# A change to a kernel

A Trainium2 kernel in raw Bass. Each change is traced through the code before it is run; then its result is given, and at the end why.

## The inputs

From the reference program:

~~~python
kernel_name = 'mk_gnn_resnorm_d4_gnn_r8_8b0f88'
~~~

The reference program's inputs, by name, type and shape:

~~~text
x: float32 [12500, 32]
src: int32 [212500]
dst: int32 [212500]
edge_attr_3: float32 [212500, 3]
L0_gnn_W1: float32 [32, 64]
L0_gnn_b1: float32 [64]
L0_gnn_W2: float32 [64, 64]
L0_gnn_b2: float32 [64]
L0_gnn_W3: float32 [64, 64]
L0_gnn_b3: float32 [64]
L0_gnn_W4: float32 [64, 32]
L0_gnn_b4: float32 [32]
L2_gnn_W1: float32 [64, 32, 32]
L2_gnn_R1: float32 [32, 32]
L2_gnn_b1: float32 [32]
L2_gnn_g1: float32 [32]
L2_gnn_be1: float32 [32]
L2_gnn_W2: float32 [64, 32, 32]
L2_gnn_R2: float32 [32, 32]
L2_gnn_b2: float32 [32]
L2_gnn_g2: float32 [32]
L2_gnn_be2: float32 [32]
L2_gnn_W3: float32 [64, 32, 32]
L2_gnn_R3: float32 [32, 32]
L2_gnn_b3: float32 [32]
L2_gnn_g3: float32 [32]
L2_gnn_be3: float32 [32]
L3_gnn_w: float32 [4, 32, 32]
L3_gnn_fc_w: float32 [1, 64]
L3_gnn_fc_b: float32 [1]
L3_gnn_bias: float32 [32]
~~~

## The kernel

This version passes the check below. Parts that the changes do not touch are left out, as marked.

~~~python
from contextlib import ExitStack
import concourse.bass as bass
from concourse import mybir
F32 = mybir.dt.float32
BF16 = mybir.dt.bfloat16
F16 = mybir.dt.float16
F8 = mybir.dt.float8e4
I32 = mybir.dt.int32
ALU = mybir.AluOpType
ACT = mybir.ActivationFunctionType
AX = mybir.AxisListType
DVE = mybir.EngineType.DVE
P = 128
N = 12500
C = 32
HID = 64
NT = -(-N // P)
NP = NT * P
LAST_ROWS = N - (NT - 1) * P
E = 212500
G = 16
TW = 12
GW = 144
SUB = 4
SUBS = G // SUB
AHEAD = 8
BASIS_AT = (0, 2, 4, 6)
ET = 1664
RING = 4
TURNS = ET // (RING * G)
# ... lines 31 to 33 left out
BN = BT * P
QT = P // C
QUADS = (0, BT - QT)
BLOCKS = NT // BT
RCH = ET // P
LINEAR = ["gin1", "gin2", "gcn1", "gcn2"]
LW = 12
KN = 5
KSTEP = 2
PAIR = 40
PN = PAIR * KN
# ... lines 45 to 50 stand in the diff
ROWB = NCH * HIS * PN
CHB = HIS * PN
NEAR_HALVES = {"gin1": 24, "gin2": 36, "gcn1": 22, "gcn2": 22}
DENSE = {p: ET - G * n for p, n in NEAR_HALVES.items()}
DENSE_NODES = {"gin1": 9800, "gin2": 8400, "gcn1": PAIRS * PN, "gcn2": PAIRS * PN}
UNIT = 2
UN = UNIT * PN
UNITS = {"gin1": DENSE_NODES["gin1"] // PN, "gin2": DENSE_NODES["gin2"] // UN, "gcn1": DENSE_NODES["gcn1"] // UN,
         "gcn2": DENSE_NODES["gcn2"] // UN}
CUT = 48
SEEN = max(DENSE.values()) + CUT
# ... lines 62 to 64 left out
DENSE_FROM = 3
# ... lines 66 to 75 left out
HEADS = 4
SCAL = 2 * HEADS
# ... lines 78 to 82 left out
DIST = 14
PAIR_RING = 8
# ... lines 85 to 90 stand in the diff
def chunk_halves(q):
    return STARTS[q] // G, SIZES[q] // G, sum(SIZES[:q]) // G
def near_halves(p):
    return NEAR_HALVES.get(p, HALVES)
class Signal:
    WAY = ["close"]
    def __init__(self, sem, plan, lead=0, wide=None):
        self.sem, self.lead = sem, lead
# ... lines 99 to 106 left out
    def plan(self):
        return self.plans[self.WAY[0]]
    def events(self, phase):
# ... lines 110 to 115 stand in the diff
    with ctx:
        def sb(name, shape, dt=F32):
            return ctx.enter_context(nc.sbuf_tensor(name, shape, dt))
        def sem(name):
            return ctx.enter_context(nc.semaphore(name))
# ... lines 121 to 127 left out
        TABLE = {"gin1": x, "gin2": tab_h, "gcn1": tabs["gcn1"], "gcn2": tabs["gcn2"], "sp1": tabs["sp1"],
# ... lines 129 to 132 left out
        SPLINE = ["sp1", "sp2", "sp3"]
# ... lines 134 to 136 left out
        nodes = sb("nodes", [P, SCAL * ET])
# ... lines 138 to 146 left out
        xn = sb("xn", [P, NT, C])
        xc_flat = sb("xc", [P, NT * C])
# ... lines 149 to 153 left out
        code = xc_flat[:, 0:KCOLS * P]
# ... lines 155 to 161 left out
        pairs_at = KC + ET + DIST
        pairs = nodes[:, pairs_at:pairs_at + PAIR_RING * ET // 2].bitcast(BF16).rearrange("p (d e) -> p d e", d=PAIR_RING)
        grid_at = SCAL * ET - KCOLS * 2 * P
# ... lines 165 to 177 stand in the diff
        lo_oh = nodes[:, code_at:code_at + SUB * P].bitcast(BF16).rearrange("p (s t n) -> p s t n", s=2, n=P)
        code_at += SUB * P
        code_iota = nodes[:, code_at:code_at + KC // 2].bitcast(F16)
# ... lines 181 to 199 left out
        work = sb("work", [P, 11144])
        at = [0]
        def carve(words):
            at[0] += words
            assert at[0] <= 11144
            return work[:, at[0] - words:at[0]]
# ... lines 206 to 213 left out
        at[0] = fork
        mom = carve(2 * K12 * (GW + TW)).rearrange("p (h k n) -> p h k n", h=2, k=K12)
        vb = carve(AHEAD * K12 * TW).rearrange("p (s k j) -> p s k j", s=AHEAD, k=K12)
        at[0] = fork
        oh_half = carve(2 * G * GW).rearrange("p (h t j) -> p h t j", h=2, j=GW)
        uh = carve(SUBS * SUB * P).rearrange("p (s t n) -> p s t n", s=SUBS, n=P)
        at[0] = RING * G * L3ROW
# ... lines 221 to 224 left out
        at[0] = RING * G * HID
        oh_rows = carve(2 * G * WIN).rearrange("p (h t j) -> p h t j", h=2, j=WIN)
        at[0] = RING * G * HID
# ... lines 228 to 230 left out
        at[0] = near_fork + 11 * P
        parts3g = carve(NT * 3 * C // 2).bitcast(BF16).rearrange("p (t c) -> p t c", c=3 * C)
        at[0] = 3 * G * (C + 4)
# ... lines 234 to 239 stand in the diff
        xt = carve(2 * BN).rearrange("p (h n) -> p h n", h=2)
        stn = carve(2 * BT * C).rearrange("p (h t c) -> p h t c", h=2, c=C)
        sq = carve(NT * C).rearrange("p (t c) -> p t c", c=C)
# ... lines 243 to 245 left out
        at[0] = 0
        cst = [carve(ET) for _ in range(2)]
# ... lines 248 to 257 stand in the diff
        cuts = sb("cuts", [P, len(LINEAR) - 1, CUT], BF16)
        crowd = sb("crowd", [P, 1])
# ... lines 260 to 268 left out
        ident = sb("ident", [P, P])
        ident4 = sb("ident4", [P, C])
        ident_b = sb("ident_b", [P, P], BF16)
# ... lines 272 to 315 left out
        ps = ctx.enter_context(nc.psum_tensor("ps", [P, 8, 512], F32))
# ... lines 317 to 328 left out
        sums_ready = Signal(sem("sums_ready"), {**near_subs, "apply": chunked * SUBS}, lead=RING * SUBS, wide=every)
        added = Signal(sem("added"), {p: SUB * near_subs[p] for p in LINEAR}, lead=2 * SUB,
# ... lines 331 to 351 left out
        firsts_known = sem("firsts_known")
        dst_rows_in = sem("dst_rows_in")
        edges_known = sem("edges_known")
        edges_in = sem("edges_in")
# ... lines 356 to 361 stand in the diff
        counts_out = [sem("counts_out0"), sem("counts_out1")]
# ... lines 363 to 365 left out
        basis_made = Signal(sem("basis_made"), {p: halves for p in SPLINE}, wide={})
        hat_step = Signal(sem("hat_step"), {p: 3 * halves for p in SPLINE}, wide={})
# ... lines 368 to 377 left out
        gathered = {p: [sem(f"got_{p}{r}") for r in range(RING)] for p in TABLE if p not in SPLINE}
        quarter_in = [[sem(f"quarter_in{r}{s}") for s in range(SUBS)] for r in range(RING)]
# ... lines 380 to 388 left out
        pairs_in = sem("pairs_in")
        pairs_made = sem("pairs_made")
        pairs_summed = sem("pairs_summed")
        consts = sem("consts")
        loads = sem("loads")
        rw_clear = sem("rw_clear")
        xload = sem("xload")
# ... lines 396 to 434 left out
        def two_ways(eng, rest, counters=()):
# ... lines 436 to 447 left out
        def ring_uses(p, close, r):
            n = 0
            for q in PASSES[1 if close else 0:PASSES.index(p)]:
                ring = ring_of(q, close)
# ... lines 452 to 455 left out
        def moment_place(t):
            at_ = 256 * (t % 2)
# ... lines 458 to 462 left out
        def subs_after(p, c):
            total, chunks = near_halves(p) * SUBS, (UNITS[p] - 1) * NCH
            first, last = (max(n - NCH, 0) * total // chunks for n in (c, c + 1))
            return [divmod(m, SUBS) for m in range(first, last)]
        def dense_blocks(e):
            n = STEPS - DENSE_FROM
            return range(NT * (e - DENSE_FROM) // n, NT * (e - DENSE_FROM + 1) // n) if e >= DENSE_FROM else range(0)
        def hold(eng, name, s, value):
            eng.wait_ge(s, value)
# ... lines 472 to 478 stand in the diff
                    quarter_landed(eng, name, p, r, s, uses)
# ... lines 480 to 488 left out
        def flat(bank, n, rows_=P):
# ... lines 490 to 548 left out
            sp.dma_start(near_idx, src_tile[:, DENSE["gin1"]:ET]).then_inc(near_idx_in, 16)
# ... lines 550 to 553 left out
                        sp.wait_ge(evicted.sem, evicted.done("gin1", STEPS * j + (STEPS - 1)))
# ... lines 555 to 616 left out
                    sp.wait_ge(scal_copied.sem, scal_copied.done("collect", halves - 1))
# ... lines 618 to 629 left out
        def _(pool):
            pool.memset(rw[:, :, :], 0.0).then_inc(rw_clear, 1)
            pool.memset(ones[:, :], 1.0).then_inc(consts, 1)
            pool.memset(ident[:, :], 0.0).then_inc(consts, 1)
            pool.memset(real[:, :], 1.0).then_inc(consts, 1)
            pool.iota(iota_i[:, :], pattern=[[1, GW]], base=0, channel_multiplier=0).then_inc(consts, 1)
            pool.wait_ge(consts, 4)
            pool.affine_select(out=ident[:, :], in_=ident[:, :], compare_op=ALU.not_equal, fill=1.0, base=0,
                               pattern=[[-1, P]], channel_multiplier=1).then_inc(consts, 1)
            pool.affine_select(out=real[:, :], in_=real[:, :], compare_op=ALU.is_ge, fill=0.0,
                               base=LAST_ROWS - 1, pattern=[[0, 1]], channel_multiplier=-1).then_inc(consts, 1)
            pool.iota(group_i[:, :], pattern=[[KN * P, KCOLS]], base=0, channel_multiplier=KN).then_inc(consts, 1)
            pool.iota(code_i, pattern=[[1, KC]], base=0, channel_multiplier=0).then_inc(consts, 1)
# ... lines 643 to 661 stand in the diff
                if near and p != "gin1":
                    before = LINEAR[LINEAR.index(p) - 1]
# ... lines 664 to 675 left out
                def half(k, r, use, held):
                    if p in SPLINE:
                        hold(pool, "pool", u_ready.sem, u_ready.done(p, SUBS * (k - RING) + SUBS - 1))
                    elif p == "collect":
                        hold(pool, "pool", scal_copied.sem, scal_copied.done(p, k - RING))
                        hold(pool, "pool", rows_out[r], 16 * use)
                    else:
# ... lines 683 to 689 stand in the diff
                            place = held[:, k * G + t:k * G + t + 1]
                        pool.indirect_dma_start(
                            out=rows(p, r)[:, t, 0:ROW[p]], out_offset=None, in_=TABLE[p],
                            in_offset=bass.IndirectOffsetOnAxis(ap=place, axis=0),
# ... lines 694 to 703 stand in the diff
                    return
                with pool.Fori(0, turns) as i:
# ... lines 706 to 712 left out
        def _(pe):
# ... lines 714 to 770 left out
            def near_sums(p, k, h, s, row):
                g = SUBS * k + s
                bank, at_ = sums_place(p, s)
# ... lines 774 to 785 left out
                        pe.wait_ge(evicted.sem, evicted.done("gin1", step - 3))
                    nc.tensor.matmul(ps[:, 2 * ring + q, 0:KC], lo_oh[:, (b // SUB) % 2, (b + q) % SUB, :],
                                     code_oh[:, (b + q) % CODE_RING, :], start=True, stop=True).then_inc(built.sem, 1)
            def near_gin1(p):
                def dense(j, h, e):
                    blocks_ = dense_blocks(e)
                    if e == DENSE_FROM:
                        hold(pe, "pe", evicted.sem, evicted.done(p, STEPS * j + (STEPS - 1)))
                        hold(pe, "pe", unit_added.sem, unit_added.done(p, j - 2))
                        pe.sem_inc(asked_pe, 1)
                    for t in blocks_:
                        last = nc.tensor.matmul(ps[0:SPLIT1, 7, 256 * h:256 * h + PN], parts1[:, t, 0:SPLIT1],
                                                staged_counts[:, h, t * PN:(t + 1) * PN], start=(t == 0),
                                                stop=(t == NT - 1))
                    if e == STEPS - 1:
                        last.then_inc(pair_used.sem, 1)
# ... lines 802 to 809 stand in the diff
                            f = STEPS * x + e
                            build_counts(TURN_K * turn + KSTEP * f, KSTEP * f, 2 * STEPS * turn + f,
# ... lines 812 to 821 stand in the diff
            def piece_product(p, c, r, landed, sides, bank):
                hold(pe, "pe", piece_in[r], landed * 16)
                pe.sem_inc(asked_pe, 1)
                blocks_ = range(c * HIS, min((c + 1) * HIS, NT))
                for part, m in sides if c < NCH - 1 else sides[::-1]:
                    for t in blocks_:
                        hi = t - c * HIS
                        got = piece(r)[:, :, hi * PN:(hi + 1) * PN]
                        to = ps[0:m, bank, 0:UN].rearrange("p (g n) -> p g n", g=UNIT)
# ... lines 831 to 833 left out
            def near_pass(p):
                ring = ring_of(p, True)
                sides = [(high_mid, P), (low, HID)] if p == "gin2" else [(parts3g, 3 * C)]
                pe.wait_ge(parts_ready, LINEAR.index(p) + 1)
                for c in range(UNITS[p] * NCH):
                    (u, ch), r = divmod(c, NCH), c % PIECES
                    if ch == 0:
                        hold(pe, "pe", unit_added.sem, unit_added.done(p, u - 4))
                    piece_product(p, ch, r, c // PIECES + 1 + pieces_before(p, r), sides, u % 4)
# ... lines 843 to 849 stand in the diff
                def times_kernels(k, h, part):
                    if part == 0:
# ... lines 852 to 950 left out
            def node_phase(p, close):
# ... lines 952 to 964 left out
                for b in range(BLOCKS):
# ... lines 966 to 979 left out
                    for j in range(BT):
                        to = (lambda w: ps[:, 4 + b % 4, j * w:(j + 1) * w])
# ... lines 982 to 1006 left out
            pe.wait_ge(consts, 6)
            pe.wait_ge(xload, 16 * 4)
            for b in range(BLOCKS):
                pe.wait_ge(turned.sem, turned.done("x", b - 2))
                for j in range(BT):
                    last = nc.tensor.transpose(flat(2 * (b % 2), BN, C)[:, j * P:(j + 1) * P], xn[:, b * BT + j, :],
                                               ident[:, :])
# ... lines 1014 to 1038 stand in the diff
                for p in LINEAR[1:]:
                    (near_pass if close else edge_pass)(p)
# ... lines 1041 to 1064 left out
        def _(act):
# ... lines 1066 to 1076 left out
            def turn(name):
                with act.Fori(0, BLOCKS // 2) as i:
                    for h in range(2):
# ... lines 1080 to 1084 left out
                        else:
                            dst, src = acc[0:C, bass.ds(b * BN, BN)], flat(2 * h, BN, C)
                        nc.scalar.activation(dst, src, ACT.Copy).then_inc(turned.sem, 1)
            def hidden(p):
                bias = {"gin1": b1c, "gin2": b3c}[p]
                def relu(b):
                    bank = 0 if p == "gin1" else 2 * (b % 2)
# ... lines 1092 to 1109 left out
                        act.wait_ge(bas_ready.sem, bas_ready.done("gin1", k))
                        act.dma_start(basis_d[:, bass.ds(k * (G * BASIS), G * BASIS)],
                                      bas[:, h, :, :].rearrange("p t k -> p (t k)")).then_inc(bas_out[h], 16)
            def evict_counts():
                def turn_(turn):
                    for x in range(2):
                        out_ = staged_counts[:, x, 0:NT * PN].rearrange("p (m q w) -> p q m w", q=PAIR, w=KN)
# ... lines 1117 to 1122 stand in the diff
                            act.wait_ge(built.sem, built.done("gin1", TURN_K * turn + (KSTEP * f + KSTEP - 1)))
                            nc.scalar.activation(out_[:, KSTEP * e:KSTEP * (e + 1), :, :],
                                                 ps[:, 2 * ring:2 * ring + KSTEP, 0:KC].rearrange("p q (m w) -> p q m w", w=KN),
                                                 ACT.Copy, saturate=False).then_inc(evicted.sem, 1)
# ... lines 1127 to 1153 left out
            def collect():
                with act.Fori(0, TURNS) as i:
                    for r in range(RING):
                        k = RING * i + r
                        hold(act, "act", gathered["collect"][r], (i + 1) * (16 * G))
                        act.dma_start(edge_rows[:, bass.ds(k * (G * L3ROW), G * L3ROW)],
                                      rows("collect", r).rearrange("p t c -> p (t c)")).then_inc(rows_out[r], 16)
                        nc.scalar.activation(tilech[:, :, bass.ds(k * G, G)],
                                             rows("collect", r)[:, :, C:L3ROW].rearrange("p t c -> p c t"),
                                             ACT.Copy).then_inc(scal_copied.sem, 1)
# ... lines 1164 to 1170 stand in the diff
                        first, n, _ = chunk_halves(q)
                        if first <= k < first + n:
                            to = tile_of[q % 2][:, :, (k - first) * G:(k - first + 1) * G]
                            last = nc.scalar.activation(to, rows("collect", r)[:, :, C:L3ROW].rearrange("p t c -> p c t"), ACT.Copy)
                    last.then_inc(scal_copied.sem, 1)
                def rows_out_of_ps(q):
                    n = SIZES[q]
                    for c in range(SCAL):
                        hold(act, "act", rows_turned_ps, SCAL * q + c + 1)
                        nc.scalar.activation(row_of[:, c * MOST:c * MOST + n], ps[:, c % 4, 0:n], ACT.Copy).then_inc(rows_turned, 1)
# ... lines 1181 to 1194 left out
            def chunk_turns(name, n):
                with act.Fori(0, n // 2) as i:
                    for h in range(2):
                        c = 2 * i + h
                        hold(act, "act", cturn_ps.sem, cturn_ps.done(name, c))
                        src = flat(0, ET)
                        if name == "rows":
                            dst = big[:, bass.ds(c * ET, ET)]
                        else:
                            src = src.rearrange("p (r q) -> p r q", r=RCH)
# ... lines 1205 to 1207 left out
            act.dma_start(near_src[0:CHECKED, 0:ET], src_row[0:CHECKED, :]).then_inc(pairs_in, 16)
            act.dma_start(near_src[0:CHECKED, ET:ET + DIST],
                          rows_of_src[ET:ET * (CHECKED + 1)].rearrange("(p e) -> p e", e=ET)[:, 0:DIST]).then_inc(pairs_in, 16)
            act.wait_ge(ones_set, 1)
            nc.scalar.activation(warm[:, :], work[:, C:C + 1], ACT.Copy)
            act.wait_ge(consts, 9)
            for b in range(BLOCKS):
                act.wait_ge(turned_ps.sem, turned_ps.done("x", b))
                nc.scalar.activation(acc[0:C, b * BN:(b + 1) * BN], flat(2 * (b % 2), BN, C), ACT.Copy).then_inc(turned.sem, 1)
            act.wait_ge(rw_clear, 1)
            for dst, src in LOADS:
# ... lines 1219 to 1228 stand in the diff
                else:
                    store_basis()
# ... lines 1231 to 1262 left out
        def _(dve):
# ... lines 1264 to 1269 left out
            def link(ins):
                count[0] += 1
                ins.then_inc(chain, 1)
                dve.wait_ge(chain, count[0])
# ... lines 1274 to 1513 left out
            def add_near(p, k, s, q, first):
                m, g = acc_rows(p), SUBS * k + s
                bank, at_ = sums_place(p, s)
# ... lines 1517 to 1532 left out
            def near_gin1(p):
                def add_pair(j, h, n_added):
                    dve.wait_ge(added.sem, added.done(p, n_added - 1))
                    hold(dve, "dve", pair_used.sem, pair_used.done(p, j))
                    to = acc[0:SPLIT1, bass.ds(j * PN, PN)]
                    v.tensor_tensor(to, to, ps[0:SPLIT1, 7, 256 * h:256 * h + PN], ALU.add).then_inc(unit_added.sem, 1)
                def turn_(turn, k=None, y=0):
                    if k is not None:
# ... lines 1541 to 1547 stand in the diff
                            add_pair(2 * turn + (x - 2), x, G * k + 8 * x)
                        s, q = divmod(b - KSTEP * NEAR_AT[0] - CODE_RING, PAIR // 2)
                        if 0 <= s < SUBS and q < SUB:
                            if s % 2 == 0 and q == 0:
                                dve.wait_ge(unit_added.sem, unit_added.done(p, 2 * turn + (x - 2)))
# ... lines 1553 to 1558 stand in the diff
                    turn_(k + 1, k, k % 3)
                add_pair(UNITS[p] - 1, (UNITS[p] - 1) % 2, added.events(p))
            def near_pass(p):
                def add_unit(u, n_added):
                    m = P if p == "gin2" else 3 * C
                    dve.wait_ge(added.sem, added.done(p, n_added - 1))
                    hold(dve, "dve", piece_used.sem, piece_used.done(p, NCH * u + (NCH - 1)))
                    to = acc[0:m, u * UN:(u + 1) * UN]
                    v.tensor_tensor(to, to, ps[0:m, u % 4, 0:UN], ALU.add).then_inc(unit_added.sem, 1)
                    dve.wait_ge(unit_added.sem, unit_added.done(p, u))
                dve.wait_ge(acc_clear, BLOCKS * LINEAR.index(p))
                near_one_hots(p, 0, 0)
                n_added = 0
                for c in range(UNITS[p] * NCH):
# ... lines 1573 to 1575 left out
                    for k, s in subs_after(p, c):
# ... lines 1577 to 1580 left out
                        n_added += SUB
                        if s == 0:
# ... lines 1583 to 1593 stand in the diff
                    high, mid, lo = (parts3g[:, :, q * C:(q + 1) * C] for q in range(3))
                    left, src = xc[:, :, :], tb
                link(v.tensor_copy(high, src))
                link(v.tensor_tensor(left, src, high, ALU.subtract))
                link(v.tensor_copy(mid, left))
                link(v.tensor_tensor(lo, left, mid, ALU.subtract))
                dve.sem_inc(parts_ready, 1)
# ... lines 1601 to 1830 left out
            def table():
                link(v.tensor_copy(stat[:, 0:1], epsc[:, :]))
                dve.sem_inc(table_ready, PARTS)
# ... lines 1834 to 1861 stand in the diff
            link(v.memset(group_n[:, 0:1], float(NT // 2)))
            link(v.memset(group_n[:, 1:2], float((NT - 1) // 2)))
# ... lines 1864 to 1882 left out
            first = by_half(first_target.bitcast(I32))[:, :, 0:1].broadcast_to([P, ET // G, G])
            link(v.tensor_tensor(by_half(target), by_half(target.bitcast(I32)), first, ALU.subtract))
# ... lines 1885 to 1890 stand in the diff
            link(v.tensor_reduce(most_pairs[:, :], close_pairs[:, :], axis=AX.X, op=ALU.max))
            ask_pe(v.scalar_tensor_tensor(far[0:CHECKED, :], most_pairs[:, :], float(LW - MOST_CLOSE), far[0:CHECKED, :],
# ... lines 1893 to 1897 left out
            for p in LINEAR[:-1]:
                for t, off in ((DENSE[p], ALU.is_gt), (DENSE[p] + CUT, ALU.is_lt)):
                    link(v.tensor_scalar(far_i[:, :], base[:, t:t + 1], DENSE_NODES[p] - 0.5, None, off))
# ... lines 1901 to 1917 stand in the diff
            def rest(close):
                def aggregate(p):
# ... lines 1920 to 1924 left out
                    else:
# ... lines 1926 to 1935 stand in the diff
                    cut_off("gin1", ALU.add)
                    for h in range(2):
# ... lines 1938 to 1944 stand in the diff
                dve.wait_ge(loads, 16 * len(LOADS))
                node_phase("gin1", close)
                table()
                for which in range(2):
                    part = vtmp[:, which * HEADS:(which + 1) * HEADS, :]
# ... lines 1950 to 1954 left out
                dve.wait_ge(fm_done.sem, fm_done.done("gin1", BLOCKS - 1))
# ... lines 1956 to 2010 left out
                    dve.wait_ge(scal_copied.sem, scal_copied.done("collect", halves - 1))
# ... lines 2012 to 2029 left out
    x, src, dst, attr = (np.asarray(a) for a in (x, src, dst, edge_attr_3))
# ... lines 2031 to 2061 left out
~~~

## The check

Each version is built for the chip and then run in the instruction-level simulator with its race detector on. The run must end, and the outputs must be finite and agree with the reference within bounds. A version can fail by a data race, a semaphore race, a deadlock, NaN or inf, wrong values, a read of memory that it has not written, or a refusal by the build. The simulator fills memory that was never written with NaN and refuses most reads of bytes that still belong to an earlier tile.

## Change 1, to the kernel above

~~~diff
--- before.py
+++ after.py
@@ -45,6 +45,7 @@
 PAIRS = 50
 KT = PAIRS * PAIR
 KCOLS = KT // P + 1
+EARLY = 4
 KC = NT * KN
 NCH = 9
 HIS = 11
@@ -85,6 +86,8 @@
 MOST_CLOSE = 5
 CHECKED = -(-SEEN * P // ET)
 FAR_OFF = 1024.0
+TILES = -(-E // P)
+LATE = {q: (4 * q - 3, 4 * q - 2) for q in (1, 2, 3)}
 assert ET * P >= E and NT % BT == 0 and BLOCKS % 2 == 0 and ET % P == 0 and HALVES * G == ET
 def ring_of(p, close):
     return 3 if close and p == "gin1" else RING
@@ -110,6 +113,8 @@
         return self.plan[phase]
     def done(self, phase, k):
         return k + (self.bases[self.WAY[0]][phase] + self.lead + 1)
+def skipped(p, k, close):
+    return ET - TILES if close and k == near_halves(p) - 1 else 0
 def build(nc, x, src_tile, dst_tile, dst_base, half_base, src_row, dst_ext, attr_tile, gW1, gb1, gW2, gb2, gW3, gb3,
           gW4, gb4, sW, sR, sb_, sg, sbe, aw, fc_w, fc_b, abias, out):
     ctx = ExitStack()
@@ -165,13 +170,7 @@
         assert pairs_at + PAIR_RING * ET // 2 <= grid_at
         dst_rows = nodes[:, grid_at:grid_at + KCOLS * P].bitcast(I32).rearrange("p (c e) -> p c e", e=P)
         dst_less = nodes[:, grid_at + KCOLS * P:grid_at + 2 * KCOLS * P].rearrange("p (c e) -> p c e", e=P)
-        edge_src, edge_dst = (nodes[:, grid_at + q * KCOLS * P:grid_at + (q + 1) * KCOLS * P].bitcast(I32)
-                              .rearrange("p (c e) -> p c e", e=P) for q in range(2))
-        x_left = nodes[:, 0:NT * C].rearrange("p (t c) -> p t c", c=C)
-        rel = nodes[:, KC:KC + KCOLS * P].rearrange("p (c e) -> p c e", e=P)
-        grid_code, grid_lo = (nodes[:, NT * C + q * KCOLS * P:NT * C + (q + 1) * KCOLS * P]
-                              .rearrange("p (c e) -> p c e", e=P) for q in range(2))
-        assert KC + KCOLS * P <= NT * C and NT * C + 2 * KCOLS * P <= grid_at
+        x_left = nodes[:, ROWB // 4:ROWB // 4 + NT * C].rearrange("p (t c) -> p t c", c=C)
         code_at = ROWB // 2
         code_oh = nodes[:, code_at:code_at + CODE_RING * KC // 2].bitcast(BF16).rearrange("p (s n) -> p s n", s=CODE_RING)
         code_at += CODE_RING * KC // 2
@@ -234,6 +233,8 @@
         oh_near1 = carve(3 * G * LW).rearrange("p (h t j) -> p h t j", h=3, j=LW)
         parts1 = carve(NT * (SPLIT1 + 1) // 2).bitcast(BF16).rearrange("p (t c) -> p t c", c=SPLIT1 + 1)
         src_lo = carve(KCOLS * P)
+        late_at = at[0]
+        carve(2 * EARLY * P)
         at[0] = 0
         hid = carve(2 * BN).rearrange("p (h n) -> p h n", h=2)
         at[0] = max(at[0], RING * G * C)
@@ -248,10 +249,17 @@
         cont = cst[0]
         t1, pen_f, pen_b, pen_self = (carve(ET) for _ in range(4))
         target, first_target = pen_b, pen_self
-        setup_cols = [pen_f[:, SEEN + q * KCOLS:SEEN + (q + 1) * KCOLS] for q in range(7)]
+        setup_at = KCOLS * P + NEAR_HALVES["gin1"] * G
+        setup_cols = [xc_flat[:, setup_at + q * KCOLS:setup_at + (q + 1) * KCOLS] for q in range(7)]
         group_f, tiles_before, in_tile = setup_cols[0:3]
         group_i, tile_edge, first_edge, first_ext = (a.bitcast(I32) for a in setup_cols[3:7])
-        assert SEEN + 7 * KCOLS <= ET
+        setup_at += 7 * KCOLS
+        chunk_code = xc_flat[:, setup_at:setup_at + EARLY * P].rearrange("p (c e) -> p c e", e=P)
+        assert setup_at + EARLY * P <= NT * C
+        def chunk_edges(q):
+            first_at = RING * G * (C + 4) if q == 0 else late_at
+            return (work[:, first_at + j * EARLY * P:first_at + (j + 1) * EARLY * P].rearrange("p (c e) -> p c e", e=P)
+                    for j in range(2))
         whf = big[:, NP + WIN:NP + WIN + HEADS * C].rearrange("p (h c) -> p h c", c=C)
         fcr = big[:, NP + WIN + HEADS * C:NP + WIN + (HEADS + 2) * C].rearrange("p (s c) -> p s c", c=C)
         vtmp = carve(SCAL * C).rearrange("p (s c) -> p s c", c=C)
@@ -356,6 +364,8 @@
         grid_made = sem("grid_made")
         grid_turned_ps = sem("grid_turned_ps")
         grid_turned = sem("grid_turned")
+        late_turned_ps = sem("late_turned_ps")
+        late_turned = sem("late_turned")
         pairs_used = sem("pairs_used")
         parts_ready = sem("parts_ready")
         acc_clear = sem("acc_clear")
@@ -472,7 +482,10 @@
             if name == "pool":
                 eng.sem_inc(asked_pool, 1)
         def quarter_landed(eng, name, p, r, s, uses):
-            hold(eng, name, quarter_in[r][s], uses * (16 * SUB) + 16 * SUB * TURNS * SPLINE.index(p))
+            missed = 0
+            if Signal.WAY[0] == "close" and (r, s) == (RING - 1, SUBS - 1):
+                missed = 16 * (ET - TILES) * (SPLINE.index(p) + (1 if isinstance(uses, int) and uses == TURNS else 0))
+            hold(eng, name, quarter_in[r][s], uses * (16 * SUB) + (16 * SUB * TURNS * SPLINE.index(p) - missed))
         def half_landed(eng, name, p, r, uses):
             if p in SPLINE:
                 for s in range(SUBS):
@@ -643,19 +656,26 @@
             pool.memset(acc[:, :], 0.0).then_inc(consts, 1)
             single_src = src_row.rearrange("p e -> (p e)").rearrange("(e c) -> e c", c=1)
             single_dst = dst_ext.rearrange("(e c) -> e c", c=1)
+            def rows_of_tiles(c0, c1):
+                for c in range(c0, c1):
+                    pool.indirect_dma_start(
+                        out=dst_rows[:, c, :], out_offset=None, in_=single_dst,
+                        in_offset=bass.IndirectOffsetOnAxis(ap=tile_edge[:, c:c + 1], axis=0),
+                    ).then_inc(dst_rows_in, 16)
+            def edges_of_chunk(q):
+                to_src, to_dst = chunk_edges(q)
+                for c in range(EARLY):
+                    for to, single, at_ in ((to_src, single_src, first_edge), (to_dst, single_dst, first_ext)):
+                        pool.indirect_dma_start(
+                            out=to[:, c, :].bitcast(I32), out_offset=None, in_=single,
+                            in_offset=bass.IndirectOffsetOnAxis(ap=at_[:, q * EARLY + c:q * EARLY + c + 1], axis=0),
+                        ).then_inc(edges_in, 16)
             hold(pool, "pool", firsts_known, 1)
-            for c in range(KCOLS):
-                pool.indirect_dma_start(
-                    out=dst_rows[:, c, :], out_offset=None, in_=single_dst,
-                    in_offset=bass.IndirectOffsetOnAxis(ap=tile_edge[:, c:c + 1], axis=0),
-                ).then_inc(dst_rows_in, 16)
-            hold(pool, "pool", edges_known, 2)
-            for c in range(KCOLS):
-                for to, single, at_ in ((edge_src, single_src, first_edge), (edge_dst, single_dst, first_ext)):
-                    pool.indirect_dma_start(
-                        out=to[:, c, :], out_offset=None, in_=single,
-                        in_offset=bass.IndirectOffsetOnAxis(ap=at_[:, c:c + 1], axis=0),
-                    ).then_inc(edges_in, 16)
+            rows_of_tiles(0, EARLY)
+            hold(pool, "pool", edges_known, 1)
+            edges_of_chunk(0)
+            hold(pool, "pool", firsts_known, 2)
+            rows_of_tiles(EARLY, KCOLS)
             def gathers(p, close=True):
                 near, ring = close and p in UNITS, ring_of(p, close)
                 turns, hpt = (near_halves(p) // RING if near else TURNS), RING
@@ -683,7 +703,8 @@
                         hold(pool, "pool", sums_ready.sem, sums_ready.done(p, SUBS * (k - ring) + SUBS - 1))
                     if held is None:
                         hold(pool, "pool", idx_in[r], (use + 1) * 16 + 16 * ring_uses(p, close, r))
-                    for t in range(G):
+                    last = skipped(p, k, close) if isinstance(k, int) else 0
+                    for t in range(G - last):
                         if held is None:
                             place = idx[:, r, t:t + 1]
                         else:
@@ -694,10 +715,19 @@
                         ).then_inc(quarter_in[r][t // SUB] if p in SPLINE else gathered[p][r], 16)
                 if close and p == "gin1":
                     hold(pool, "pool", near_idx_in, 16)
+                    hold(pool, "pool", edges_known, 2)
                     for k in range(near_halves(p)):
+                        for q in LATE:
+                            if k == LATE[q][0] - 1:
+                                hold(pool, "pool", late_turned_ps, 2 * EARLY * (q - 1))
+                                edges_of_chunk(q)
                         half(k, k % ring, k // ring, near_idx)
                     return
-                if close and p != "gin2":
+                if close and p == "gin2":
+                    for k in range(near_halves(p)):
+                        half(k, k % ring, k // ring, None)
+                    return
+                if close:
                     hold(pool, "pool", all_src_in, 16)
                     for k in range(near_halves(p)):
                         half(k, k % ring, k // ring, all_src[:, DENSE[p] if near else 0:])
@@ -802,8 +832,17 @@
                 def near(k, y, s, i):
                     if s == 0:
                         hold(pe, "pe", onehot_ready.sem, onehot_ready.done(p, k))
-                        hold(pe, "pe", gathered[p][y], (i + 1) * (16 * G))
+                        hold(pe, "pe", gathered[p][y], (i + 1) * (16 * G) - 16 * skipped(p, k, True))
                     near_sums(p, k, y, s, lambda q: rows(p, y)[:, s * SUB + q, 0:acc_rows(p)])
+                def turn_late(q, n):
+                    if n == 0:
+                        hold(pe, "pe", grid_made, q + 1)
+                    m = 2 * EARLY * (q - 1) + n
+                    if m >= 3:
+                        pe.wait_ge(late_turned, m - 2)
+                    part = chunk_code if n < EARLY else next(iter(chunk_edges(q)))
+                    nc.tensor.transpose(ps[:, 6, (1 + m % 3) * P:(2 + m % 3) * P], part[:, n % EARLY, :],
+                                        ident[:, :]).then_inc(late_turned_ps, 1)
                 def turn_(turn, phase, k=None, y=0, i=0):
                     for x in range(2):
                         for e in range(STEPS):
@@ -812,10 +851,14 @@
                                          (2 * STEPS * phase + f) % 3)
                             if k is not None and f in NEAR_AT:
                                 near(k, y, NEAR_AT.index(f), i)
+                            for q in LATE:
+                                if turn == LATE[q][1] and f % 4 == 0 and f < 4 * 2 * EARLY:
+                                    turn_late(q, f // 4)
+                            if turn == 0 and x == 1 and e == DENSE_FROM:
+                                pe.wait_ge(parts_ready, 1)
                             if k is not None or x == 1:
                                 dense(2 * turn + (x - 1), 1 - x, e)
-                pe.wait_ge(grid_turned, 8)
-                pe.wait_ge(parts_ready, 1)
+                pe.wait_ge(grid_turned, 2)
                 turn_(0, 0)
                 for k in range(near_halves(p)):
                     turn_(k + 1, k + 1, k, k % 3, k // 3)
@@ -843,7 +886,7 @@
                     for k, s in subs_after(p, c):
                         if s == 0:
                             hold(pe, "pe", onehot_ready.sem, onehot_ready.done(p, k))
-                            hold(pe, "pe", gathered[p][k % ring], (k // ring + 1) * (16 * G))
+                            hold(pe, "pe", gathered[p][k % ring], (k // ring + 1) * (16 * G) - 16 * skipped(p, k, True))
                         near_sums(p, k, k % 3, s, lambda q: rows(p, k % ring)[:, s * SUB + q, 0:acc_rows(p)])
             def moments(p):
                 l = SPLINE.index(p)
@@ -1014,25 +1057,24 @@
                 last.then_inc(turned_ps.sem, 1)
             pe.wait_ge(turned.sem, turned.done("x", BLOCKS - 1))
             for d in range(DIST):
-                pe.wait_ge(pairs_made, d + 1)
+                pe.wait_ge(pairs_made, max(d + 1, PAIR_RING))
                 for c0 in range(0, ET, 512):
                     c1 = min(c0 + 512, ET)
                     last = nc.tensor.matmul(flat(0, ET, CHECKED)[:, c0:c1], ident_b[0:CHECKED, 0:CHECKED],
                                             pairs[0:CHECKED, d % PAIR_RING, c0:c1], start=(d == 0), stop=(d == DIST - 1))
                 last.then_inc(pairs_used, 1)
+            pe.wait_ge(grid_made, 1)
+            for part, bank in ((chunk_code, 4), (next(iter(chunk_edges(0))), 5)):
+                for c in range(EARLY):
+                    last = nc.tensor.transpose(ps[:, bank, c * P:(c + 1) * P], part[:, c, :], ident[:, :])
+                last.then_inc(grid_turned_ps, 1)
             answer(lambda: nc.tensor.transpose(ps[0:1, 7, 0:P], far[:, :], ident[:, :]))
-            pe.wait_ge(grid_made, 1)
-            for q in range(KCOLS // SUB):
-                for part, bank in ((grid_code, q), (grid_lo, 4 + q)):
-                    for c in range(SUB):
-                        last = nc.tensor.transpose(ps[:, bank, c * P:(c + 1) * P], part[:, q * SUB + c, :], ident[:, :])
-                    last.then_inc(grid_turned_ps, 1)
             def rest(close):
                 (near_gin1 if close else edge_pass)("gin1")
                 if close:
                     pe.wait_ge(evicted.sem, evicted.done("gin1", KT // KSTEP - 1))
                 else:
-                    pe.wait_ge(grid_turned, 8)
+                    pe.wait_ge(grid_turned, 2)
                 pe.wait_ge(loads, 16 * len(LOADS))
                 node_phase("gin1", close)
                 answer(lambda: nc.tensor.transpose(ps[:, 7, 0:NT], cnt_rows[:, :], ident[0:NT, 0:NT]))
@@ -1117,6 +1159,8 @@
                         for e in range(STEPS):
                             f = STEPS * x + e
                             ring = (2 * STEPS * turn + f) % 3
+                            if (turn, x, e) == (0, 1, 0):
+                                act.wait_ge(parts_ready, 1)
                             if e == 0:
                                 hold(act, "act", counts_out[x], 16 * turn + 16)
                                 hold(act, "act", pair_used.sem, pair_used.done("gin1", 2 * turn + (x - 2)))
@@ -1164,7 +1208,7 @@
             def collect_in_chunks():
                 def keep(k):
                     r, got = k % RING, []
-                    hold(act, "act", gathered["collect"][r], (k // RING + 1) * (16 * G))
+                    hold(act, "act", gathered["collect"][r], (k // RING + 1) * (16 * G) - 16 * skipped("collect", k, True))
                     act.dma_start(edge_rows[:, k * (G * L3ROW):(k + 1) * (G * L3ROW)],
                                   rows("collect", r).rearrange("p t c -> p (t c)")).then_inc(rows_out[r], 16)
                     for q in range(len(STARTS)):
@@ -1219,10 +1263,9 @@
                 act.dma_start(dst, src).then_inc(loads, 16)
             for h in range(2):
                 act.sem_inc(counts_out[h], 16)
-            for q in range(KCOLS // SUB):
-                for part, bank, n in ((code, q, 2 * q + 1), (src_lo, 4 + q, 2 * q + 2)):
-                    act.wait_ge(grid_turned_ps, n)
-                    nc.scalar.activation(part[:, q * SUB * P:(q + 1) * SUB * P], ps[:, bank, :], ACT.Copy).then_inc(grid_turned, 1)
+            for part, bank, n in ((code, 4, 1), (src_lo, 5, 2)):
+                act.wait_ge(grid_turned_ps, n)
+                nc.scalar.activation(part[:, 0:EARLY * P], ps[:, bank, :], ACT.Copy).then_inc(grid_turned, 1)
             def rest(close):
                 if close:
                     evict_counts()
@@ -1541,7 +1584,14 @@
                         firsts = firsts_from(k * G + DENSE[p], G)
                     for b in range(TURN_K):
                         code_one_hots(TURN_K * turn + b, b)
+                        for q in LATE:
+                            if turn == LATE[q][0] and b % 8 == 4 and b < 64:
+                                code_step(q, b // 8)
+                            if turn == LATE[q][1] and b % 8 == 3 and b >= 11 and b < 11 + 64:
+                                late_column(q, b // 8 - 1)
                         if k is None:
+                            if b % 6 == 5 and b // 6 < 5:
+                                split_step(b // 6)
                             continue
                         x, from_ = divmod(b, PAIR)
                         if from_ == 6:
@@ -1553,6 +1603,27 @@
                             add_near(p, k, s, q, firsts[SUB * s + q])
                         if b == PAIR:
                             near_one_hots(p, k + 1, (y + 1) % 3)
+                def late_column(q, n):
+                    m, c = 2 * EARLY * (q - 1) + n, q * EARLY + n % EARLY
+                    dve.wait_ge(late_turned_ps, m + 1)
+                    part = code if n < EARLY else src_lo
+                    v.tensor_copy(part[:, c * P:(c + 1) * P],
+                                  ps[:, 6, (1 + m % 3) * P:(2 + m % 3) * P]).then_inc(late_turned, 1)
+                    if n == 2 * EARLY - 1:
+                        dve.wait_ge(late_turned, m + 1)
+                def split_step(n):
+                    high, mid, lo = (parts1[:, :, j:j + C] for j in (0, C + 1, 2 * C + 1))
+                    if n == 0:
+                        link(v.memset(parts1[:, :, C:C + 1], 1.0))
+                    elif n == 1:
+                        link(v.tensor_copy(high, xn[:, :, :]))
+                    elif n == 2:
+                        link(v.tensor_tensor(x_left, xn[:, :, :], high, ALU.subtract))
+                    elif n == 3:
+                        link(v.tensor_copy(mid, x_left))
+                    else:
+                        link(v.tensor_tensor(lo, x_left, mid, ALU.subtract))
+                        dve.sem_inc(parts_ready, 1)
                 near_one_hots(p, 0, 0)
                 turn_(0)
                 for k in range(near_halves(p)):
@@ -1583,11 +1654,7 @@
                             near_one_hots(p, k + 1, (k + 1) % 3)
                 add_unit(UNITS[p] - 1, n_added)
             def split_rows(p):
-                if p == "gin1":
-                    high, mid, lo = (parts1[:, :, q:q + C] for q in (0, C + 1, 2 * C + 1))
-                    left, src = x_left, xn[:, :, :]
-                    link(v.memset(parts1[:, :, C:C + 1], 1.0))
-                elif p == "gin2":
+                if p == "gin2":
                     dve.wait_ge(stored, 16 * PARTS)
                     high, mid, lo, left, src = (high_mid[:, :, 0:HID], high_mid[:, :, HID:], low, tb_h, tb_h)
                 else:
@@ -1834,28 +1901,63 @@
             for r in range(RING):
                 link(v.memset(rows("gin1", r)[:, :, C:], 1.0))
             dve.sem_inc(ones_set, 1)
-            dve.wait_ge(consts, 7)
-            link(v.tensor_copy(ident_b[:, :], ident[:, :]))
-            link(v.tensor_copy(group_f[:, :], group_i[:, :]))
-            dve.wait_ge(xload, 16 * 4)
-            for c in range(KCOLS):
-                link(v.tensor_scalar(pen_f[:, 0:SEEN], first_target.bitcast(I32)[:, 0:SEEN], group_f[:, c:c + 1], None,
-                                     ALU.is_lt, ALU.add, accum_out=tiles_before[:, c:c + 1]))
-            link(v.tensor_scalar(tiles_before, tiles_before, -1.0, 0.0, ALU.add, ALU.max))
-            v.tensor_scalar(tile_edge, tiles_before, float(P), 1.0, ALU.mult, ALU.add).then_inc(firsts_known, 1)
-            dve.wait_ge(firsts_known, 1)
-            dve.wait_ge(pairs_in, 32)
-            for d in range(DIST):
+            def close_sources(d):
                 if d >= PAIR_RING:
                     dve.wait_ge(pairs_used, d - PAIR_RING + 1)
                 v.tensor_tensor(pairs[0:CHECKED, d % PAIR_RING, :], near_src[0:CHECKED, 0:ET],
                                 near_src[0:CHECKED, d + 1:d + 1 + ET], ALU.is_equal).then_inc(pairs_made, 1)
-            by_slot = (lambda a: a[:, :].unsqueeze(2).broadcast_to([P, KCOLS, P]))
-            dve.wait_ge(dst_rows_in, 16 * KCOLS)
-            link(v.tensor_tensor(dst_less, dst_rows, by_slot(group_i), ALU.is_lt))
-            link(v.tensor_reduce(in_tile[:, :], dst_less, axis=AX.X, op=ALU.add))
-            v.scalar_tensor_tensor(first_edge, tiles_before, float(P), in_tile, ALU.mult, ALU.add).then_inc(edges_known, 1)
-            v.tensor_tensor(first_ext, tile_edge, in_tile, ALU.add).then_inc(edges_known, 1)
+            def count_tiles(c0, c1):
+                for c in range(c0, c1):
+                    link(v.tensor_scalar(pen_f[:, 0:SEEN], first_target.bitcast(I32)[:, 0:SEEN], group_f[:, c:c + 1], None,
+                                         ALU.is_lt, ALU.add, accum_out=tiles_before[:, c:c + 1]))
+            def last_tiles(c0, c1):
+                link(v.tensor_scalar(tiles_before[:, c0:c1], tiles_before[:, c0:c1], -1.0, 0.0, ALU.add, ALU.max))
+                v.tensor_scalar(tile_edge[:, c0:c1], tiles_before[:, c0:c1], float(P), 1.0, ALU.mult,
+                                ALU.add).then_inc(firsts_known, 1)
+            def first_edges(c0, c1):
+                dve.wait_ge(dst_rows_in, 16 * c1)
+                link(v.tensor_tensor(dst_less[:, 0:c1 - c0, :], dst_rows[:, c0:c1, :], by_slot(c0, c1), ALU.is_lt))
+                link(v.tensor_reduce(in_tile[:, c0:c1], dst_less[:, 0:c1 - c0, :], axis=AX.X, op=ALU.add))
+                link(v.scalar_tensor_tensor(first_edge[:, c0:c1], tiles_before[:, c0:c1], float(P), in_tile[:, c0:c1],
+                                            ALU.mult, ALU.add))
+                v.tensor_tensor(first_ext[:, c0:c1], tile_edge[:, c0:c1], in_tile[:, c0:c1], ALU.add).then_inc(edges_known, 1)
+            by_slot = (lambda c0, c1: group_i[:, c0:c1].unsqueeze(2).broadcast_to([P, c1 - c0, P]))
+            def code_step(q, step):
+                srcs, dsts = chunk_edges(q)
+                if step == 0:
+                    dve.wait_ge(edges_in, 32 * EARLY * (q + 1))
+                    link(v.tensor_scalar(chunk_code, srcs.bitcast(I32), 1.0 / P, 0.5 / P - 0.5, ALU.mult, ALU.add))
+                elif step == 1:
+                    link(v.tensor_tensor(dsts, dsts.bitcast(I32), by_slot(q * EARLY, (q + 1) * EARLY), ALU.subtract))
+                elif step == 2:
+                    link(v.tensor_scalar(chunk_code, chunk_code, float(3 * 2 ** 22), None, ALU.add))
+                elif step == 3:
+                    link(v.tensor_scalar(chunk_code, chunk_code, -float(3 * 2 ** 22), None, ALU.add))
+                elif step == 4:
+                    link(v.scalar_tensor_tensor(srcs, chunk_code, -float(P), srcs.bitcast(I32), ALU.mult, ALU.add))
+                elif step == 5:
+                    link(v.scalar_tensor_tensor(chunk_code, chunk_code, float(KN), dsts, ALU.mult, ALU.add))
+                elif step == 6:
+                    link(v.tensor_scalar(dsts, dsts, 0.5 - KN, FAR_OFF, ALU.add, ALU.mult))
+                else:
+                    v.tensor_tensor(chunk_code, chunk_code, dsts, ALU.max).then_inc(grid_made, 1)
+                    dve.wait_ge(grid_made, q + 1)
+            dve.wait_ge(pairs_in, 32)
+            for d in range(PAIR_RING - 1):
+                close_sources(d)
+            dve.wait_ge(consts, 7)
+            link(v.tensor_copy(ident_b[:, :], ident[:, :]))
+            link(v.tensor_copy(group_f[:, :], group_i[:, :]))
+            close_sources(PAIR_RING - 1)
+            dve.wait_ge(xload, 16 * 4)
+            count_tiles(0, EARLY)
+            last_tiles(0, EARLY)
+            count_tiles(EARLY, 10)
+            first_edges(0, EARLY)
+            count_tiles(10, KCOLS)
+            last_tiles(EARLY, KCOLS)
+            for d in range(PAIR_RING, DIST):
+                close_sources(d)
             dve.wait_ge(consts, 8)
             link(v.memset(epsc[:, :], EPS))
             link(v.memset(car[:, :], 0.0))
@@ -1885,6 +1987,9 @@
             link(v.scalar_tensor_tensor(target, target, float(LW - GW), loc[:, 0:ET], ALU.add, ALU.max))
             link(v.tensor_reduce(far[:, :], target, axis=AX.X, op=ALU.max))
             link(v.scalar_tensor_tensor(far[:, :], crowd[:, :], float(N), far[:, :], ALU.mult, ALU.max))
+            for step in range(8):
+                code_step(0, step)
+            first_edges(EARLY, KCOLS)
             dve.wait_ge(pairs_used, DIST)
             link(v.tensor_reduce(close_pairs[:, :], flat(0, ET, CHECKED).rearrange("p (t e) -> p t e", e=P), axis=AX.X,
                                  op=ALU.add))
@@ -1901,17 +2006,6 @@
                     link(v.scalar_tensor_tensor(far[0:1, :], far_i[:, :], float(N), far[0:1, :], ALU.mult, ALU.max))
             link(v.tensor_scalar(far_i[:, :], far[0:1, :], LW - 0.5, None, ALU.is_gt))
             dve.sem_inc(far_known, 1)
-            dve.wait_ge(edges_in, 32 * KCOLS)
-            srcs, dsts = edge_src, edge_dst
-            link(v.tensor_scalar(grid_code, srcs, 1.0 / P, 0.5 / P - 0.5, ALU.mult, ALU.add))
-            link(v.tensor_tensor(rel, dsts, by_slot(group_i), ALU.subtract))
-            link(v.tensor_scalar(grid_code, grid_code, float(3 * 2 ** 22), None, ALU.add))
-            link(v.tensor_scalar(grid_code, grid_code, -float(3 * 2 ** 22), None, ALU.add))
-            link(v.scalar_tensor_tensor(grid_lo, grid_code, -float(P), srcs, ALU.mult, ALU.add))
-            link(v.scalar_tensor_tensor(grid_code, grid_code, float(KN), rel, ALU.mult, ALU.add))
-            link(v.tensor_scalar(rel, rel, 0.5 - KN, FAR_OFF, ALU.add, ALU.mult))
-            v.tensor_tensor(grid_code, grid_code, rel, ALU.max).then_inc(grid_made, 1)
-            dve.wait_ge(grid_made, 1)
             link(v.tensor_copy(half_prev[:, 1:], base.rearrange("p (k t) -> p k t", t=G)[:, :, 0]))
             own = by_half(base[0:1, :])[:, :, 0:1].broadcast_to([1, ET // G, G])
             link(v.tensor_tensor(by_half(offs[:, :]), by_half(base[:, :]), own, ALU.subtract))
@@ -1926,10 +2020,9 @@
                         edge_pass(p)
                 if close:
                     link(v.tensor_copy(code_iota, code_i))
-                    split_rows("gin1")
                     cut_off("gin1", ALU.subtract)
                     dve.wait_ge(turned.sem, turned.done("x", BLOCKS - 1))
-                    dve.wait_ge(grid_turned, 2 * KCOLS // SUB)
+                    dve.wait_ge(grid_turned, 2)
                     link(v.memset(staged_pad, 0.0))
                     near_gin1("gin1")
                     dve.wait_ge(unit_added.sem, unit_added.done("gin1", unit_added.events("gin1") - 1))
@@ -1938,7 +2031,7 @@
                         dve.wait_ge(counts_out[h], 16 * (1 + PAIRS // 2))
                 else:
                     dve.wait_ge(turned.sem, turned.done("x", BLOCKS - 1))
-                    dve.wait_ge(grid_turned, 2 * KCOLS // SUB)
+                    dve.wait_ge(grid_turned, 2)
                     edge_pass("gin1")
                 dve.wait_ge(added.sem, added.done("gin1", added.events("gin1") - 1))
                 dve.sem_inc(counted, 1)
~~~

### Trace

1. Hunks in order.
 - Constants: `EARLY = 4`, `TILES`, `LATE`, and helper `skipped`.
 - Layout: `x_left` moves in `nodes`; the old grid tiles go; `late_at` is carved in `work`; `setup_cols` and `chunk_code` move to `xc_flat`; `chunk_edges` is new.
 - Semaphores `late_turned_ps` and `late_turned`; `quarter_landed` subtracts `missed`.
 - Pool: tile rows and edges are fetched in pieces, three chunks inside gin1; the last half gathers `G - last`; gin2 is unrolled.
 - PE: shortened waits, `turn_late` in bank 6, a later `parts_ready` wait, chunk 0 transposed into banks 4 and 5.
 - ACT: a `parts_ready` wait, a shorter collect wait, `code` and `src_lo` filled only for chunk 0.
 - DVE: `code_step`, `late_column`, `split_step`, reordered setup, `grid_turned` at 2.

2. Space. KT = 2000, so KCOLS = 16 and KCOLS*P = 2048. `setup_at` = 2048 + 384 = 2432, plus 112 is 2544, plus 512 is 3056, at most NT*C = 3136. In `work`, `oh_near1` ends at 1728 + 576 = 2304. If SPLIT1 is 97, `parts1` takes 98*98/2 = 4802 and ends at 7106, `src_lo` ends at 9154, and the late pair ends at 10178 of 11144. Everything fits.

3. Does the chunk 0 buffer, `work` 2304..3328, meet `parts1` at 2304? `parts1` is now written by `split_step` inside turn 0. Before that, DVE executes `dve.wait_ge(grid_turned, 2)`, which follows both chunk 0 transposes. The memset of `rows("gin1", r)` ends at 4*16*36 = 2304. The overlap is ordered in time.

4. Setup handshakes. `rows_of_tiles(0, EARLY)` raises `dst_rows_in` to 64, which `first_edges(0, EARLY)` awaits. Pool cannot issue tile 4 until it has seen `edges_known` 1, so later increments cannot fill the 64. The second wait, 256, is the full count. The removed `dve.wait_ge(firsts_known, 1)` covered DVE's own `tile_edge`; now the `dst_rows_in` wait implies that Pool saw `firsts_known`, for both ranges. `first_edge` is linked before the `first_ext` increment, so Pool sees both.

5. Does PE read `ident_b` too early, given that `close_sources` now precedes its copy? PE waits for `max(d + 1, PAIR_RING)`, eight, and the eighth pair is made after the linked `ident_b` copy. From d = 8, DVE needs `pairs_used`, which PE raises without anything later from DVE. PE then waits for `grid_made` 1 before `answer`; DVE finishes `code_step(0, ...)` before asking. No cycle appears.

6. Chunk 0 arithmetic. `edges_in` reaches 2*4*16 = 128, equal to `32 * EARLY * (q + 1)`. Steps 1 and 4 rewrite int words as floats in place, elementwise. `chunk_code` has all reads linked. The ACT copy into `src_lo` (7106..7618) lies over `target`; the last printed read of `target`, the `far` reduce, precedes `code_step`, hence `grid_made` and the copy.

7. Late chunks by hand. Pool fetches q = 1, 2, 3 before k = 0, 4, 8, after `late_turned_ps` 0, 8, 16. For q = 1 the threshold is empty, but the buffer then only overlays `first_target` and part of `vtmp`; `edges_known` 2 comes after the last printed `first_target` read. DVE codes q = 1 in turn 1 at b = 4, 12, ..., 60, eight steps. PE transposes in turn 2 at f = 0, 4, ..., 28, eight times. DVE copies at b = 11, 19, ..., 67, eight times. For q = 2 Pool waits for eight transposes of turn 2, and half 4 is first needed in turn 5. PE in turn 2 needs half 1 only, already issued. q = 3 repeats this with 16 in turn 6.

8. The PSUM ring: m = 3 reuses slot 0 after `late_turned` 1, m = 23 after 21. PE at f = 4n needs column n-3, which DVE copies at b = 8n - 13, earlier than the one-hots that PE needs at that f. Column n awaits the transpose at f = 4n, while DVE has already supplied one-hots through b = 8n + 11. No deadlock. The code columns of chunk 1 begin at 512, turn 6; chunk 2 at 1024, turn 12; chunk 3 at 1536, turn 19. They are ready after turns 2, 6 and 10.

9. Could bank 6 be shared wrongly? `build_counts` uses banks 0 to 5 and dense products bank 7. The late slots are columns 128 to 511. `sums_place` is left out, so whether near sums keep to the first 128 is not visible. The Trainium skill's PSUM page says that a `first_mm` matmul clears the whole bank's bits, yet only open accumulation would suffer; `added` counts SUB results per sub, so the near sums look like single matmuls. The page also makes different engines on one bank and quadrant a collision. The passing dense code has PE waiting only for `j - 2`, thus filling half of bank 7 while DVE may read the other half; so the check seems to go by bytes, though that is an inference.

10. `x_left` is words 4950..8086, inside the h = 1 staged counts. ACT first writes there at turn 0, x = 1, and waits for `parts_ready` at (0, 1, 0). DVE runs splits at b = 5, 11, 17, 23, 29, before b = 40. PE's first dense read, at x = 1, e = 3, has its own wait. The earlier `pairs` reads are over by `pairs_used` DIST. `ring` indexes PSUM by `turn`, so `turn` is a Python integer there and the tuple comparison works.

11. Skipping. TILES = 1661, so 3 tiles are left out of the last half; 1661*128 = 212608 covers E. Gin1 k = 23 has r = 2, i = 7: 13 gathers, wait 2048 - 48 = 2000. Gcn and collect subtract alike. The skipped slots hold rows of an earlier half, written and finite. All three tiles are padding, whose one-hots must already add nothing to real nodes.

12. Splines: in the last half, r = 3, only quarter 3 loses 48, matching (RING-1, SUBS-1). Earlier splines are subtracted by index. A register `uses` on the last turn would wait 48 too many and hang; the callers in `moments` are left out. The integer test suggests a peeled or unrolled last turn, but this is unproved. SP waits on gin2 gathers are also unseen.

13. Weighing. Every printed handshake closes. The riskiest visible access is the late gather over reused `work`, closed by `hold(pool, "pool", late_turned_ps, 2 * EARLY * (q - 1))` together with `edges_known` 2. The remaining risks are a hang from a hidden waiter expecting the full gather count, then a byte overlap in bank 6. The forecast is a pass.

Verdict before the run: it passes the check (chance of passing: 70 in 100).

### Result

The version failed with a data race.

~~~text
PsumBankConflict: PSUM bank conflict (core 0): DVE READ(ps) and the earlier PE WRITE(ps) both use PSUM bank 6, partitions 0-31, and nothing orders them: the earlier instruction is PE instruction #644 and engine DVE is only synchronized with PE instructions through #638.
Prior Instruction I-30831 :  PE Matmult out=[dt.float32@ps_set+3108:[[4096, 33], [1, 12]]] in=[dt.float32@work_set+1956:[[11144, 128], [1, 12]], dt.float32@work_set+684:[[11144, 128], [1, 33]]] start_tensor_calc=True stop_tensor_calc=True tile_size=(128, 64) tile_position=(0, 0)  update:S[sums_ready]++1
Current Instruction I-66496 : DVE TensorCopy wait:S[late_turned_ps]>=1 out=[dt.float32@xc_set+512:[[3136, 128], [1, 128]]] in=[dt.float32@ps_set+3200:[[4096, 128], [1, 128]]]  update:S[late_turned]++1
~~~

## Trying a fix

The message sets a DVE read of bank 6, words 3200 to 3327, against a PE near-sum write at word 3108 of that bank: disjoint columns, but one bank and quadrant. Change 1 put turn_late there. Column n waits only for the transpose at f = 4n; by b = 8n + 11 DVE has supplied later one-hots, so PE can go on to near sums. Likewise transpose n may meet the copy of column n-1, and a transpose may meet add_near's read. Step 9 saw the sharing but inferred that bytes decide. Banks 0 to 5 and 7 are busy, so bank 6 needs strict turns: earlier adds finished, two transposes, both copies, then near sums. Doing this at each NEAR_AT step, with DVE copying after one-hot KSTEP * f + KSTEP - 1, covers every such pair.

~~~diff
--- before.py
+++ after.py
@@ -835,13 +835,14 @@
                         hold(pe, "pe", gathered[p][y], (i + 1) * (16 * G) - 16 * skipped(p, k, True))
                     near_sums(p, k, y, s, lambda q: rows(p, y)[:, s * SUB + q, 0:acc_rows(p)])
-                def turn_late(q, n):
-                    if n == 0:
+                def turn_late(q, k, s):
+                    if s == 0:
                         hold(pe, "pe", grid_made, q + 1)
-                    m = 2 * EARLY * (q - 1) + n
-                    if m >= 3:
-                        pe.wait_ge(late_turned, m - 2)
-                    part = chunk_code if n < EARLY else next(iter(chunk_edges(q)))
-                    nc.tensor.transpose(ps[:, 6, (1 + m % 3) * P:(2 + m % 3) * P], part[:, n % EARLY, :],
-                                        ident[:, :]).then_inc(late_turned_ps, 1)
+                    pe.wait_ge(added.sem, added.done(p, G * k + SUB * s - 1))
+                    for n in (2 * s, 2 * s + 1):
+                        m = 2 * EARLY * (q - 1) + n
+                        part = chunk_code if n < EARLY else next(iter(chunk_edges(q)))
+                        nc.tensor.transpose(ps[:, 6, (1 + m % 3) * P:(2 + m % 3) * P], part[:, n % EARLY, :],
+                                            ident[:, :]).then_inc(late_turned_ps, 1)
+                    pe.wait_ge(late_turned, 2 * EARLY * (q - 1) + 2 * s + 2)
                 def turn_(turn, phase, k=None, y=0, i=0):
                     for x in range(2):
@@ -850,9 +851,9 @@
                             build_counts(TURN_K * turn + KSTEP * f, KSTEP * f, 2 * STEPS * turn + f,
                                          (2 * STEPS * phase + f) % 3)
+                            for q in LATE:
+                                if turn == LATE[q][1] and f in NEAR_AT:
+                                    turn_late(q, k, NEAR_AT.index(f))
                             if k is not None and f in NEAR_AT:
                                 near(k, y, NEAR_AT.index(f), i)
-                            for q in LATE:
-                                if turn == LATE[q][1] and f % 4 == 0 and f < 4 * 2 * EARLY:
-                                    turn_late(q, f // 4)
                             if turn == 0 and x == 1 and e == DENSE_FROM:
                                 pe.wait_ge(parts_ready, 1)
@@ -1588,6 +1589,7 @@
                             if turn == LATE[q][0] and b % 8 == 4 and b < 64:
                                 code_step(q, b // 8)
-                            if turn == LATE[q][1] and b % 8 == 3 and b >= 11 and b < 11 + 64:
-                                late_column(q, b // 8 - 1)
+                            if turn == LATE[q][1] and b % KSTEP == KSTEP - 1 and b // KSTEP in NEAR_AT:
+                                for n in range(2):
+                                    late_column(q, 2 * NEAR_AT.index(b // KSTEP) + n)
                         if k is None:
                             if b % 6 == 5 and b // 6 < 5:
@@ -1606,5 +1608,6 @@
                 def late_column(q, n):
                     m, c = 2 * EARLY * (q - 1) + n, q * EARLY + n % EARLY
-                    dve.wait_ge(late_turned_ps, m + 1)
+                    if n % 2 == 0:
+                        dve.wait_ge(late_turned_ps, m + 2)
                     part = code if n < EARLY else src_lo
                     v.tensor_copy(part[:, c * P:(c + 1) * P],
~~~

PE now holds near sums until both copies are counted, and DVE copies only after both transposes, so bank 6 alternates. DVE has already issued every one-hot that PE needs at that f, so the meeting should not deadlock. Four NEAR_AT steps times two give the eight columns of a chunk. The risks are left-out details of code_one_hots and the near schedule, and a later fault such as a gather count in the spline passes that this race hid. Chance of passing: 77 in 100.

The patched version passed the check.

The run bears out that bank 6 lacked order between late columns and near sums; the patched version was not run on a chip. It cures the fault and keeps the late chunks, but PE now goes no further until DVE has copied a pair of columns, and DVE copies only after both transposes of the pair. The wait on `added` may repeat what the one-hots already order, and was not tested alone. The meeting point rests on the left-out `NEAR_AT` and `code_one_hots`. In "at word 3108 of that bank", 3108 counts from the start of `ps`; within bank 6 it is word 36.

## Why change 1 failed

The check keeps two engines apart by bank and partitions, not by bytes. The Trainium skill's page on PSUM says the same of the chip: a TensorE write and a VectorE read on one bank × quadrant raise `PSUM_COLLISION` even at disjoint columns, and the read mostly returns wrong data. A chip would be harmed where the two overlap in time.

Before the change, all the grid transposes were copied out before `turn_(0, 0)`, behind `pe.wait_ge(grid_turned, 8)`, so none met a near sum.

The trace in hindsight. Step 9 went wrong. It stated the bank × quadrant rule, then wrote "so the check seems to go by bytes", from bank 7 in the passing code. That example was not traced: DVE issues `add_pair` at `from_ == 6`, before the one-hot for the next b, which PE's build at e = 3 reads ahead of its dense product. So likely DVE order already keeps bank 7 apart.

Step 9 also looked for accumulation and column overlap instead of asking which wait stands between `late_column`'s read and the next `near`. `near` shows no wait on `late_turned`.

Step 8 checked that no slot is overwritten before its copy, that there is no deadlock and that the columns are ready in time, but it asked only about slots: transposes m = 1 and 2 wait for no copy, and later ones wait for `m - 2`, so PE could write one slot of bank 6 while DVE reads another. The patched version keeps the three slots but lets DVE read only after both transposes of a pair.

Step 13's "Every printed handshake closes" therefore does not support its forecast, and "a byte overlap in bank 6" names the wrong test for that bank. The hangs feared in steps 12 and 13 do not show: the patched version keeps the skipped gathers.

To carry over. When a change moves PSUM work into a loop, list every engine's accesses to that bank. For each two accesses by different engines that touch the same 32-partition quadrant, find what orders one after the other, directly or through other waits, and again when the loop comes round; separate columns give no protection.
